# Start-up restructured: constant loads split over several semaphores, weight folding reordered around the first q/k product, and image 0's projections and spreads rearranged

A Trainium2 kernel in raw Bass, reviewed for correctness before it was run.

## The reference

~~~python
import numpy as np
import jax
import jax.numpy as jnp
def _softmax(x, axis=-1):
    return jax.nn.softmax(x, axis=axis)
def _gelu(x):
    return jax.nn.gelu(x, approximate=True)
def _silu(x):
    return jax.nn.silu(x)
def _sigmoid(x):
    return jax.nn.sigmoid(x)
def _layernorm(x, axis=-1, eps=1e-05):
    m = jnp.mean(x, axis=axis, keepdims=True)
    v = jnp.var(x, axis=axis, keepdims=True)
    return (x - m) / jnp.sqrt(v + eps)
def _scatter_add(tgt, idx, src, axis=0):
    return tgt.at[idx].add(src)
def _segment_sum(src, seg, n):
    return jax.ops.segment_sum(src, seg, n)
kernel_name = 'mk_vit_tower_postln_d1_tok_img256_r4_6442ec'
def setup_inputs(seed: int=0):
    np.random.seed(seed)
    _w = jnp.asarray
    def _rec_inputs():
        import jax
        import jax.numpy as jnp
        _rk = jax.random.key(seed)
        x = -0.000395706 + 0.999959 * jax.random.normal(jax.random.fold_in(_rk, 1), (32, 1, 224, 224), jnp.float32)
        return x
    x = _rec_inputs()
    def _L0_tok_setup():
        import jax, jax.numpy as jnp
        import numpy as np
        IMAGE_SIZE = 224
        PATCH_SIZE = 7
        EMBED_DIM = 64
        NUM_PATCHES = (IMAGE_SIZE // PATCH_SIZE) ** 2
        PATCH_DIM = PATCH_SIZE ** 2
        key = jax.random.key(seed)
        kx, kw, kb, kp = jax.random.split(key, 4)
        x = jax.random.normal(kx, (64, 1, IMAGE_SIZE, IMAGE_SIZE), dtype=jnp.float32)
        bound = 1.0 / np.sqrt(PATCH_DIM)
        W = jax.random.uniform(kw, (EMBED_DIM, PATCH_DIM), minval=-bound, maxval=bound, dtype=jnp.float32)
        b = jax.random.uniform(kb, (EMBED_DIM,), minval=-bound, maxval=bound, dtype=jnp.float32)
        pos = jax.random.uniform(kp, (1, NUM_PATCHES, EMBED_DIM), dtype=jnp.float32)
        return {'x': x, 'W': W, 'b': b, 'pos': pos}
    _L0_tok_all = _L0_tok_setup()
    _L0_tok_in = {k: v for k, v in _L0_tok_all.items() if k in ('W', 'b', 'pos')}
    del _L0_tok_all
    def _L0_attn_setup():
        import jax, jax.numpy as jnp
        import numpy as np
        import math
        B, S, D = (4, 1024, 64)
        key = jax.random.key(seed)
        ks = jax.random.split(key, 9)
        s = 1.0 / math.sqrt(D)
        return {'src': jax.random.normal(ks[0], (B, S, D), dtype=jnp.float32), 'Wq': jax.random.normal(ks[1], (D, D), dtype=jnp.float32) * s, 'bq': jax.random.normal(ks[2], (D,), dtype=jnp.float32) * s, 'Wk': jax.random.normal(ks[3], (D, D), dtype=jnp.float32) * s, 'bk': jax.random.normal(ks[4], (D,), dtype=jnp.float32) * s, 'Wv': jax.random.normal(ks[5], (D, D), dtype=jnp.float32) * s, 'bv': jax.random.normal(ks[6], (D,), dtype=jnp.float32) * s, 'Wo': jax.random.normal(ks[7], (D, D), dtype=jnp.float32) * s, 'bo': jax.random.normal(ks[8], (D,), dtype=jnp.float32) * s}
    _L0_attn_all = _L0_attn_setup()
    _L0_attn_in = {k: v for k, v in _L0_attn_all.items() if k in ('Wq', 'bq', 'Wk', 'bk', 'Wv', 'bv', 'Wo', 'bo')}
    del _L0_attn_all
    def _L0_ffn_setup():
        import math
        import jax, jax.numpy as jnp
        import numpy as np
        CAPACITY_FACTOR = 1.25
        key = jax.random.key(seed)
        ks = jax.random.split(key, 5)
        B, L, D, F, E = (8, 2048, 64, 256, 8)
        h = jax.random.normal(ks[0], (B, L, D), dtype=jnp.float32)
        gate_w = jax.random.normal(ks[1], (D, E), dtype=jnp.float32) * 0.02
        gate_b = jnp.zeros((E,), dtype=jnp.float32)
        w1 = jax.random.normal(ks[2], (E, D, F), dtype=jnp.float32) * (1.0 / math.sqrt(D))
        b1 = jnp.zeros((E, F), dtype=jnp.float32)
        w2 = jax.random.normal(ks[3], (E, F, D), dtype=jnp.float32) * (1.0 / math.sqrt(F))
        b2 = jnp.zeros((E, D), dtype=jnp.float32)
        return {'h': h, 'gate_w': gate_w, 'gate_b': gate_b, 'w1': w1, 'b1': b1, 'w2': w2, 'b2': b2}
    _L0_ffn_all = _L0_ffn_setup()
    _L0_ffn_in = {k: v for k, v in _L0_ffn_all.items() if k in ('gate_w', 'gate_b', 'w1', 'b1', 'w2', 'b2')}
    del _L0_ffn_all
    return {'x': x, 'L0_tok_W': _L0_tok_in['W'], 'L0_tok_b': _L0_tok_in['b'], 'L0_tok_pos': _L0_tok_in['pos'], 'L0_attn_Wq': _L0_attn_in['Wq'], 'L0_attn_bq': _L0_attn_in['bq'], 'L0_attn_Wk': _L0_attn_in['Wk'], 'L0_attn_bk': _L0_attn_in['bk'], 'L0_attn_Wv': _L0_attn_in['Wv'], 'L0_attn_bv': _L0_attn_in['bv'], 'L0_attn_Wo': _L0_attn_in['Wo'], 'L0_attn_bo': _L0_attn_in['bo'], 'L0_ffn_gate_w': _L0_ffn_in['gate_w'], 'L0_ffn_gate_b': _L0_ffn_in['gate_b'], 'L0_ffn_w1': _L0_ffn_in['w1'], 'L0_ffn_b1': _L0_ffn_in['b1'], 'L0_ffn_w2': _L0_ffn_in['w2'], 'L0_ffn_b2': _L0_ffn_in['b2']}
def reference(x, L0_tok_W, L0_tok_b, L0_tok_pos, L0_attn_Wq, L0_attn_bq, L0_attn_Wk, L0_attn_bk, L0_attn_Wv, L0_attn_bv, L0_attn_Wo, L0_attn_bo, L0_ffn_gate_w, L0_ffn_gate_b, L0_ffn_w1, L0_ffn_b1, L0_ffn_w2, L0_ffn_b2):
    import jax
    import jax.numpy as jnp
    def _L0_tok_ref(x, W, b, pos):
        import jax, jax.numpy as jnp
        import numpy as np
        IMAGE_SIZE = 224
        PATCH_SIZE = 7
        EMBED_DIM = 64
        NUM_PATCHES = (IMAGE_SIZE // PATCH_SIZE) ** 2
        PATCH_DIM = PATCH_SIZE ** 2
        B = x.shape[0]
        p = PATCH_SIZE
        n = IMAGE_SIZE // p
        patches = x.reshape(B, n, p, n, p).transpose(0, 1, 3, 2, 4).reshape(B, n * n, p * p)
        out = jnp.einsum('bnd,ed->bne', patches, W) + b + pos
        return out
    def _L0_attn_ref(src, Wq, bq, Wk, bk, Wv, bv, Wo, bo):
        import jax, jax.numpy as jnp
        import numpy as np
        import math
        B, S, D = (4, 1024, 64)
        q = src @ Wq.T + bq
        k = src @ Wk.T + bk
        v = src @ Wv.T + bv
        row_mask = (q[:, :, 0] != 0) & (k[:, :, 0] != 0)
        mask = row_mask[:, :, None]
        scale = 1.0 / math.sqrt(D)
        scores = jnp.einsum('bid,bjd->bij', q, k) * scale
        scores = jnp.where(mask, scores, jnp.float32(-1000000000.0))
        prob = jax.nn.softmax(scores, axis=-1)
        prob = jnp.where(mask, prob, 0.0)
        out = jnp.einsum('bij,bjd->bid', prob, v)
        return out @ Wo.T + bo
    def _L0_ffn_ref(h, gate_w, gate_b, w1, b1, w2, b2):
        import math
        import jax, jax.numpy as jnp
        import numpy as np
        CAPACITY_FACTOR = 1.25
        B, L, D = h.shape
        E = gate_w.shape[1]
        T = B * L
        C = max(1, math.ceil(CAPACITY_FACTOR * T / E))
        x = h.reshape(T, D)
        logits = x @ gate_w + gate_b
        probs = jax.nn.softmax(logits, axis=-1)
        idx = jnp.argmax(probs, axis=-1)
        prb = jnp.take_along_axis(probs, idx[:, None], axis=1)[:, 0]
        one_hot = jax.nn.one_hot(idx, E, dtype=jnp.float32)
        pos = (jnp.cumsum(one_hot, axis=0) * one_hot).sum(-1).astype(jnp.int32) - 1
        kept = pos < C
        pos_safe = jnp.where(kept, pos, C)
        buf = jnp.zeros((E, C, D), dtype=h.dtype).at[idx, pos_safe].set(x, mode='drop')
        hmid = jax.nn.relu(jnp.einsum('ecd,edf->ecf', buf, w1) + b1[:, None, :])
        ybuf = jnp.einsum('ecf,efd->ecd', hmid, w2) + b2[:, None, :]
        pos_g = jnp.minimum(pos, C - 1)
        y_tok = ybuf[idx, pos_g] * (prb * kept)[:, None]
        y = y_tok.reshape(B, L, D)
        y = jnp.nan_to_num(y, nan=0.0, posinf=10000.0, neginf=-10000.0)
        return y
    h = _L0_tok_ref(x, L0_tok_W, L0_tok_b, L0_tok_pos)
    h = _layernorm(h + _L0_attn_ref(h, L0_attn_Wq, L0_attn_bq, L0_attn_Wk, L0_attn_bk, L0_attn_Wv, L0_attn_bv, L0_attn_Wo, L0_attn_bo), axis=-1)
    h = _layernorm(h + _L0_ffn_ref(h, L0_ffn_gate_w, L0_ffn_gate_b, L0_ffn_w1, L0_ffn_b1, L0_ffn_w2, L0_ffn_b2), axis=-1)
    return h
_drawn_inputs = setup_inputs
def setup_inputs(seed=0):
    import zlib
    import numpy as np
    out = dict(_drawn_inputs(seed))
    spreads = {'L0_ffn_gate_b': (0.0, 0.1), 'L0_ffn_b1': (0.0, 0.8), 'L0_ffn_b2': (0.0, 0.8)}
    factors = {'L0_attn_bq': 4.446, 'L0_attn_bk': 8.0}
    for name, (base, spread) in spreads.items():
        noise = np.random.default_rng([zlib.crc32(name.encode()), seed]).standard_normal(out[name].shape)
        drawn = base * np.exp(spread * noise) if base else spread * noise
        out[name] = jnp.asarray(drawn.astype(out[name].dtype))
    for name, factor in factors.items():
        out[name] = (out[name] * factor).astype(out[name].dtype)
    return out
~~~

## The kernel before

This version passed the check below.

Parts that the change does not touch are left out, as marked.

~~~python
from contextlib import ExitStack
import numpy as np
import concourse.bass as bass
from concourse import mybir
F32 = mybir.dt.float32
F32R = mybir.dt.float32r
BF16 = mybir.dt.bfloat16
U32 = mybir.dt.uint32
ALU = mybir.AluOpType
ACT = mybir.ActivationFunctionType
AX = mybir.AxisListType
NB = 32
S = 1024
D = 64
PATCH = 49
P = 128
NT = S // P
T = NB * S
E = 8
FF = 256
CAP = -(-5 * T // (4 * E))
EPS = 1e-5
FAR = float(1 << 20)
FMAX = 3.4028235e38
ROW = D + 2
KTOK = D + 1 + PATCH
KA = D + 1
CG = D + E
GH = CG + 2
GP = D - 1 + GH
GT = CG + 1
HALF = 512
QT = HALF // P
HB = FF // P
W1C = FF + 1
W2C = HB * D + HB
UNIT = 256
LATE = NB - 2
KHK = 1
HIK = 1
UT = UNIT // P
PAIRS = 2
CT = PAIRS * UT
REGION = T + UNIT
DUMMY = E * REGION
SLOTS = DUMMY + UNIT
BIG = float(1 << 19)
PACK = 1 << 19
NC = (NB * S // UNIT + E) // 4
HOST = [*range(6, NB + 1)]
INSIDE = len(HOST)
# ... lines 52 to 58 left out
IMAGE = [image_of(c) for c in range(NC)]
TABLES = sorted(set(IMAGE))
TAKEN = [4 * IMAGE.count(n) for n in TABLES]
STARTS = [sum(TAKEN[:i]) for i in range(len(TABLES))]
UNITS = sum(TAKEN)
LEFT = max(TAKEN)
LAST = IMAGE.index(NB - 1)
NBUF = 5
NOUT = 4
WIDE = (P, P, 1, E, E, NT, E, E * E, LEFT, E, E + 1)
DEEP = (KTOK, D, D, D, E, 1, KA)
def build(nc, x, posT, wqk, wide, deep, w, out):
    slots = nc.dram_tensor("slots", (SLOTS, ROW), F32, kind="Internal").ap()
    with ExitStack() as ctx:
        def sb(name, shape, dt=F32):
            return ctx.enter_context(nc.sbuf_tensor(name, shape, dt))
        def ps(name, shape):
            return ctx.enter_context(nc.psum_tensor(name, shape, F32))
        def sem(name):
            return ctx.enter_context(nc.semaphore(name))
# ... lines 79 to 185 left out
        p_sm = ps("p_sm", [P, 2, HALF])
        p_st = ps("p_st", [P, 2, HALF])
        p_u = ps("p_u", [P, 2, HALF])
        def flat(t):
            return t[:, :, :].rearrange("p a b -> p (a b)")
        def tiles(t, w):
# ... lines 192 to 194 left out
        def per_token(ap, n):
            return ap.unsqueeze(2).broadcast_to([P, NT, n])
        def per_column_e(ap, n):
            return ap.unsqueeze(1).broadcast_to([P, n, E])
        def per_column(ap, n):
            return ap.unsqueeze(1).broadcast_to([P, NT, n])
        def unit_rows(at):
            return slots[bass.ds(at, UNIT), :].rearrange("(p j) w -> p j w", j=UT)
        out_rows = out.rearrange("b s d -> (b s) d")
        turned = tiles(p_misc, GT)
        p_pos = p_sm[:, 1, 0:NT * E].rearrange("p (j e) -> p j e", e=E)
        p_cnt = p_sm[:, 1, NT * E:NT * E + E]
        def banks(c):
            if c < INSIDE:
                return p_misc[:, 0, :], (p_misc, p_misc), p_misc[:, 0, :]
            return p_st[:, 0, :], (p_misc, p_u), p_sm[:, 0, :]
        def back_place(c):
            return p_misc[:, 1, :] if c < INSIDE and HOST[c] < NB else p_st[:, 1, :]
        def turned_back(c):
            return back_place(c).rearrange("p (j u d) -> p u j d", j=CT, d=D)
        w_loaded = sem("w_loaded")
        x_loaded = [sem(f"x_loaded{i}") for i in range(3)]
        spread_kh = [sem(f"spread_kh{i}") for i in range(2)]
        spread_hi = [sem(f"spread_hi{i}") for i in range(3)]
        spread_lo = [sem(f"spread_lo{i}") for i in range(3)]
        free_stored = sem("free_stored")
        table_step = sem("table_step")
        table_ready = sem("table_ready")
        scattered = [sem(f"scattered{i}") for i in range(2)]
        const_set = sem("const_set")
        pool_set = sem("pool_set")
        setup_v = sem("setup_v")
        setup_p = sem("setup_p")
        qk_done = sem("qk_done")
        qk_ready = sem("qk_ready")
        kh_ready = sem("kh_ready")
        dk_ready = sem("dk_ready")
        hi_ready = sem("hi_ready")
        lo_ready = sem("lo_ready")
        v_done = sem("v_done")
        v_ready = sem("v_ready")
        sm_done = sem("sm_done")
# ... lines 237 to 277 left out
        b_rs_ready = sem("b_rs_ready")
        b_o_ready = sem("b_o_ready")
        b_scattered = [sem(f"b_scattered{i}") for i in range(NOUT)]
        set_link = sem("set_link")
        pool_step = sem("pool_step")
        sd_ready = sem("sd_ready")
        last_rows_ready = sem("last_rows_ready")
        POOL_SET = 2
        GS = 13
        NW = 4
        def of_parity(n, p, per):
            return (per // 2) * n + per - (per // 2) * p
        def run_windows(step, rounds):
            for b in range(-2, NB + 2):
                step(b, b % 6, lambda k: (b + k) // 3, lambda k: 0 <= b + k < NB)
            rounds()
        def chunk_of(b):
            return HOST.index(b) if b in HOST else None
        def max_place(n, j):
            return p_st if isinstance(n, int) and n == 0 and j % 2 else p_sm
        def projected(n, r):
            return p_u if n == 0 and r == 0 else p_misc
        def after(eng, s, value):
            if not isinstance(value, int) or value > 0:
                eng.wait_ge(s, value)
        def wait_apart(eng, s, value):
            if not isinstance(value, int):
                value = eng.lower_val(value)
                eng.wait_ge(w_loaded, 16 * NW)
            if not isinstance(value, int) or value > 0:
                eng.wait_ge(s, value)
        PS = 1
        block = ctx.enter_context(nc.Block())
        @block.sync
        def _(sp):
            sp.dma_start(xt[KA:KTOK, 0, :], x[0, :, :]).then_inc(x_loaded[0], 16)
            for dst, src in ((c_deep[:, :], deep), (w_qk[:, :], wqk),
                             (xt[0:D, :, :], posT.unsqueeze(1).broadcast_to([D, 3, S])), (c_wide[:, :], wide)):
                sp.dma_start(dst, src).then_inc(w_loaded, 16)
            for n in (1, 2):
                sp.dma_start(xt[KA:KTOK, n, :], x[n, :, :]).then_inc(x_loaded[n], 16)
            def store_free_rows():
                sp.wait_ge(pool_set, POOL_SET)
                for e in range(E + 1):
                    sp.dma_start(unit_rows(e * REGION), free[:, :, :]).then_inc(free_stored, 16)
            def load_patches(n):
                sp.wait_ge(v_done, 2 * n - 4)
                sp.wait_ge(w_loaded, 16 * NW)
                sp.dma_start(xt[KA:KTOK, n % 3, :], x[n, :, :]).then_inc(x_loaded[n % 3], 16)
            def load_chunk(c):
                r = c % NBUF
                sp.wait_ge(table_ready, TABLES.index(IMAGE[c]) + 1)
                at, e = [], []
                for u in range(2 * PAIRS):
                    named = sp.value_load(tab[0:1, 2 * PAIRS * c + u:2 * PAIRS * c + u + 1], min_val=0,
                                          max_val=PACK * (E - 1) + DUMMY)
                    at.append((named & (PACK - 1)).with_bounds(min_val=0, max_val=DUMMY))
                    e.append((named >> 19).with_bounds(min_val=0, max_val=E - 1))
                def rows_in():
                    if c == 0:
                        sp.wait_ge(free_stored, 16 * (E + 1))
                    for p in range(2):
                        sp.wait_ge(scattered[p], 16 * NT * ((IMAGE[c] + 2 - p) // 2))
                    if c >= NBUF:
                        sp.wait_ge(b_u_ready, c - NBUF + 1)
                        sp.wait_ge(b_ix_ready, c - NBUF + 1)
                    for k in range(2 * PAIRS):
                        v, u = k // 2, k % 2
                        sp.dma_start(b_in[:, r, u, v * UT:(v + 1) * UT, :], unit_rows(at[k])).then_inc(c_loaded[r], 16)
                def weights_in():
                    if c >= NBUF:
                        sp.wait_ge(b_yT_ready, c - NBUF + 1)
                    for k in range(2 * PAIRS):
                        v, u = k // 2, k % 2
                        if c < INSIDE:
                            sp.wait_ge(st_done, NT * (HOST[c] - 1) + NT // 2 + 1 + k)
                        sp.dma_start(b_w[:, r, v, u, :], w[bass.ds(e[k], 1), :, :].rearrange("a k f -> (a k) f"))\
                            .then_inc(c_loaded[r], 16)
                if c < INSIDE:
                    rows_in()
                    weights_in()
                else:
                    weights_in()
                    rows_in()
            def spread_high(n):
                k, t = n % 2, n % 3
                sp.wait_ge(kh_ready, n + 1)
                sp.dma_start(kh[k][0:D, 0:HALF].bitcast(F32), kh[k][D:P, 0:HALF].bitcast(F32))\
                    .then_inc(spread_kh[k], 16)
                sp.wait_ge(hi_ready, n + 1)
                if n >= 3:
                    sp.wait_ge(st_done, NT * (n - 2))
                for dst, src in ((hx[t][D:P, :], hi[t][0:D, :]), (hx[t][0:D, :], hi[t][D:P, :])):
                    sp.dma_start(dst.bitcast(F32), src.bitcast(F32)).then_inc(spread_hi[t], 16)
            def spread_low(n):
                t = n % 3
                sp.wait_ge(lo_ready, n + 1)
                if n >= 3:
                    sp.wait_ge(st_done, NT * (n - 2))
                for dst, src in ((lx[t][0:D, :], lo[t][D:P, :]), (lx[t][D:P, HALF:S], lo[t][0:D, HALF:S])):
                    sp.dma_start(dst.bitcast(F32), src.bitcast(F32)).then_inc(spread_lo[t], 16)
            def step(b, c, third, has):
                par = c % 2
# ... lines 381 to 390 left out
            def rounds():
                for c in range(INSIDE, NC):
                    load_chunk(c)
            run_windows(step, rounds)
            for r in range(NOUT):
                missing = 16 * UT if r == (NC - 1) % NOUT else 0
                sp.wait_ge(b_scattered[r], 16 * NT * len(range(r, NC, NOUT)) - missing)
        @block.tensor
        def _(pe):
            pe.wait_ge(w_loaded, 16 * NW)
            pe.wait_ge(setup_v, 1)
            pe.matmul(p_misc[0:D, 0, 0:D], w_v[:, :], w_oTp[:, :], start=True, stop=True)
            pe.matmul(p_misc[0:D, 1, 0:E], c_centre[:, :], w_g[:, :], start=True, stop=True)
            pe.matmul(p_sm[0:D, 0, 0:1], w_oTp[:, :], w_bv[:, :], start=True, stop=True)\
                .then_inc(setup_p, 1)
            pe.wait_ge(setup_v, 2)
            pe.matmul(p_st[0:KA, 0, 0:CG], w_bl[:, :], w_cg[:, :], start=True, stop=True)
            pe.matmul(p_st[:, 1, 0:CG], w_lj[:, :], w_cg[:, :], start=True, stop=True)\
                .then_inc(setup_p, 1)
            pe.matmul(p_u[0:KTOK, 0, 0:2 * D], w_e[:, :], w_qk[:, :], start=True, stop=True)
            pe.wait_ge(setup_v, 3)
            pe.matmul(p_u[0:KTOK, 1, 0:GP], w_e[:, :], w_all[:, :], start=True, stop=True)\
                .then_inc(setup_p, 1)
            pe.wait_ge(setup_v, 4)
            def after_qk(n):
                pe.wait_ge(kh_ready, n + 1)
            def qk_product(n, p):
                pe.wait_ge(x_loaded[n % 3], 16 * (n // 3) + 16)
                if isinstance(n, int) and n == 1:
                    after_qk(0)
                after(pe, v_ready, 2 * n - 2)
                if chunk_of(n - 3) is not None:
                    pe.wait_ge(b_yT_ready, chunk_of(n - 3) + 1)
                for a in range(2):
                    last = pe.matmul(p_misc[:, a, :], w_qkx[:, :], xt[0:KTOK, n % 3, a * HALF:(a + 1) * HALF],
                                     start=True, stop=True)
                last.then_inc(qk_done, 1)
            def project(n, p, r, qk_next):
                if r == 0:
                    pe.wait_ge(x_loaded[n % 3], 16 * (n // 3) + 16)
                    if qk_next and n > 0:
                        after_qk(n + 1)
                    after(pe, t_ready, n - 1)
                    if chunk_of(n - 1) is not None:
                        pe.wait_ge(b_xT_ready, chunk_of(n - 1) + 1)
                    if chunk_of(n - 2) is not None:
                        pe.wait_ge(b_p_ready, chunk_of(n - 2) + 1)
                elif n == 0:
                    after_qk(1)
                else:
                    pe.wait_ge(v_ready, 2 * n + 1)
                    if chunk_of(n - 1) is not None:
                        pe.wait_ge(b_relu, 2 * PAIRS * HB * (chunk_of(n - 1) + 1))
                for j in range(4):
                    t = 4 * r + j
                    last = pe.matmul(projected(n, r)[:, j // 2, (j % 2) * GP:(j % 2 + 1) * GP],
                                     xt[0:KTOK, n % 3, t * P:(t + 1) * P], w_px[:, :], start=True, stop=True)
                last.then_inc(v_done, 1)
            def max_scores(n, j):
                t = n % 3
                if j == 0:
                    pe.wait_ge(spread_kh[n % 2], 16 * (n // 2) + 16)
                    pe.wait_ge(spread_hi[t], 32 * (n // 3) + 32)
                    after(pe, shift_ready, n)
                    after(pe, pos_read, n - 2)
                after(pe, max_done, j - 1 if n == 0 else NT * n + j)
                pe.matmul(max_place(n, j)[:, 0, :], hi[t][0:D, j * P:(j + 1) * P], kh[n % 2][0:D, 0:HALF],
                          start=True, stop=True)
                pe.matmul(max_place(n, j)[:, 1, :], hx[t][D:P, j * P:(j + 1) * P], kh[n % 2][D:P, HALF:S],
                          start=True, stop=True).then_inc(sm_done, 1)
            def max_turn(n, p):
                wait_apart(pe, max_done, NT * n + NT)
                pe.transpose(p_sm[:, 0, 0:P], mx[:, p, :], c_id[:, :]).then_inc(mt_done, 1)
            def scores(n, k):
                t = n % 3
                if k == 0:
                    pe.wait_ge(spread_lo[t], 32 * (n // 3) + 32)
                    pe.wait_ge(shift_ready, n + 1)
                after(pe, exp_done, NT * n + k)
                kt = slice((NT - 1 - k) * P, (NT - k) * P)
                for upper, lower in ((hi, hx), (lo, lx)):
                    first = k == 0 and upper is hi
                    pe.matmul(p_st[:, 0, :], hx[t][0:D, kt], upper[t][0:D, 0:HALF], start=first, stop=False,
                              skip_group_check=k > 0)
                    pe.matmul(p_st[:, 1, :], hi[t][D:P, kt], lower[t][D:P, HALF:S], start=first, stop=False,
                              skip_group_check=k > 0)
                pe.matmul(p_st[:, 0, :], lx[t][0:D, kt], hi[t][0:D, 0:HALF], start=False, stop=k > 0,
                          skip_group_check=k > 0)
                last = pe.matmul(p_st[:, 1, :], lo[t][D:P, kt], hx[t][D:P, HALF:S], start=False, stop=k > 0,
                          skip_group_check=k > 0)
                if k == 0:
                    pe.matmul(p_st[:, 0, :], ones_r[0:D, :], sh[0:D, :], start=False, stop=True)
                    last = pe.matmul(p_st[:, 1, :], ones_r[D:P, :], sh[D:P, :], start=False, stop=True)
                last.then_inc(st_done, 1)
            def weighted_sum(n, p, r, halves=(0, 1)):
                if r == 0:
# ... lines 487 to 489 left out
                for a in halves:
                    for k in (2 * r, 2 * r + 1):
                        c = D * (k % 2)
                        last = pe.matmul(p_u[c:c + D, a, :], vv[:, p, NT - 1 - k, :],
                                         pT[k % 4][:, a * HALF:(a + 1) * HALF],
                                         start=(r == 0), stop=(r == 3))
                if 1 in halves:
                    last.then_inc(pv_done, 1)
            def turn_sums(n, qk_next):
                pe.wait_ge(u_ready, n + 1)
                if qk_next:
# ... lines 501 to 505 left out
                for j in range(NT):
                    last = pe.matmul(p_misc[:, j // 4, (j % 4) * GT:(j % 4 + 1) * GT],
                                     uu[:, j * P:(j + 1) * P], w_j[:, :], start=True, stop=True)
                last.then_inc(turn_done, 1)
            def rows_turn(c):
                r = c % NBUF
# ... lines 512 to 519 left out
                for j in range(CT):
                    last = pe.transpose(banks(c)[0][:, j * P:(j + 1) * P], b_x[:, j, :], c_id[:, :])
                last.then_inc(b_t_done, 1)
            def turn_back(c):
                place = back_place(c)
# ... lines 525 to 527 left out
                for j in range(CT):
                    last = pe.transpose(place[:, j * P:(j + 1) * P], b_yT[:, j // UT, j % UT * P:(j % UT + 1) * P], c_id[:, :])
                last.then_inc(b_back_done, 1)
            def up(c, f):
                r, place = c % NBUF, banks(c)[1][f]
# ... lines 533 to 545 left out
                for v in range(PAIRS):
                    for u in range(2):
                        h = slice(u * D, (u + 1) * D)
                        pe.matmul(place[:, u, v * UNIT:(v + 1) * UNIT], b_w[h, r, v, u, f * P:(f + 1) * P],
                                  b_xT[h, v, :], start=True, stop=True).then_inc(b_h_done, 1)
            def down(c):
                r, place = c % NBUF, banks(c)[2]
# ... lines 553 to 559 left out
                for v in range(PAIRS):
                    for f in range(HB):
                        for u in range(2):
                            last = pe.matmul(place[u * D:(u + 1) * D, v * UNIT:(v + 1) * UNIT],
                                             b_w[:, r, v, u, W1C + f * D:W1C + (f + 1) * D], b_h[:, f, u, v, :],
                                             start=(f == 0), stop=(f == HB - 1))
                last.then_inc(b_y_done, 1)
            def positions(n):
                pe.wait_ge(oh_ready, n + 1)
                after(pe, tail_g, GS * n)
                pe.wait_ge(max_done, NT * min(n + 3, NB) if isinstance(n, int) else NT * n + 3 * NT)
                if n in TABLES:
                    pe.matmul(p_cnt, ones16[:, :], acc[:, :], start=True, stop=False)
                    pe.matmul(p_cnt, ones16[:, :], ohs[:, :], start=False, stop=True)
                pe.matmul(p_pos, ones16[:, :], per_column(acc[:, :], E), start=True, stop=False)
                for j in range(NT):
                    pe.matmul(p_pos[:, j:NT, :], id16[:, :],
                              oh[:, j, :].unsqueeze(1).broadcast_to([P, NT - j, E]),
                              start=False, stop=False, skip_group_check=j > 0)
                pe.matmul(p_pos, strict16[:, :], per_column(ohs[:, :], E), start=False, stop=True)\
                    .then_inc(pos_done, 1)
            def step(b, c, third, has):
                par = c % 2
                q = 1 - par
                if has(0):
                    max_turn(b, par)
                if has(-2) and b < NB:
                    positions(b - 2)
                if b == -1:
                    project(0, q, 0, True)
                if has(2):
                    qk_product(b + 2, par)
                m, back = chunk_of(b), chunk_of(b - 1)
                for k in range(NT):
                    if has(0):
                        scores(b, k)
                    if has(1):
                        max_scores(b + 1, k)
                    if has(-1):
                        if k == 0:
                            weighted_sum(b - 1, q, 3)
                        if k == 1:
                            turn_sums(b - 1, has(2))
                    if k == 2 and has(0):
                        weighted_sum(b, par, 0)
                    if m is not None and k == 2:
                        rows_turn(m)
                    if back is not None and b <= NB and k == 2:
                        pe.wait_ge(t_ready, min(b, NB))
                        turn_back(back)
                    if has(1) and (k == 6 or k == 3 and b >= 0):
                        project(b + 1, q, k // 6, has(2))
                    if m is not None and k in (4, 5):
                        up(m, k - 4)
                    if k == 4 and b == NB - 1 or k == 5 and b == NB:
                        positions(b - 1)
                    if m is not None and k == 7:
                        down(m)
                    if has(0):
                        if k in (4, 5):
                            weighted_sum(b, par, 1, (k - 4,))
                        if k == 7:
# ... lines 622 to 632 left out
                        rows_turn(c + 1)
                    down(c)
                turn_back(NC - 1)
            run_windows(step, rounds)
        @block.scalar
        def _(act):
            act.preload_act_table_set("natural_log_exp_and_others")
            act.wait_ge(const_set, 1)
            act.activation(b_sd[D:KA, 0:1], w_e[D:KA, D:KA], ACT.Copy)
            act.wait_ge(w_loaded, 16 * NW)
            act.wait_ge(setup_v, 4)
            def qk_copy(n):
                act.wait_ge(qk_done, n + 1)
                if n >= 1:
                    act.wait_ge(lo_ready, n)
                act.activation(qk[:, :], flat(p_misc), ACT.Copy).then_inc(qk_ready, 1)
            def k_high(n):
                act.wait_ge(dk_ready, n + 1)
                if n >= 2:
                    act.wait_ge(sm_done, NT * (n - 1))
                act.activation(kh[n % 2][D:P, :], flat(p_misc)[D:P, :], ACT.Copy).then_inc(kh_ready, 1)
            def qk_high(n):
                act.wait_ge(dk_ready, n + 1)
                if n >= 3:
                    act.wait_ge(st_done, NT * (n - 2))
                act.activation(hi[n % 3][:, :], qk[:, :], ACT.Copy).then_inc(hi_ready, 1)
            def v_copy(n, p, r):
                act.wait_ge(v_done, 2 * n + r + 1)
                if r == 0:
                    after(act, pv_done, 4 * n - 4)
                    after(act, uc_ready, n - 1)
                pv = projected(n, r)[:, :, 0:2 * GP].rearrange("p a (t c) -> p a t c", c=GP)
                t = slice(4 * r, 4 * r + 4)
                act.activation(vv[:, p, t, 0:D - 1].rearrange("p (a t) c -> p a t c", a=2),
                               pv[:, :, :, 0:D - 1], ACT.Copy)
                act.activation(hh[:, p, t, :].rearrange("p (a t) c -> p a t c", a=2),
                               pv[:, :, :, D - 1:GP], ACT.Copy).then_inc(v_ready, 1)
            def exponent(n, k):
                act.wait_ge(st_done, NT * n + k + 1)
                after(act, pv_done, 4 * n + k // 2 - 1)
                act.activation(pT[k % 4][:, :], flat(p_st), ACT.Exp).then_inc(exp_done, 1)
            def u_copy(n):
                act.wait_ge(pv_done, 4 * n + 4)
                after(act, turn_done, n)
                act.activation(uu[:, :], flat(p_u), ACT.Copy).then_inc(u_ready, 1)
            def square(n):
                act.wait_ge(uc_ready, n + 1)
# ... lines 680 to 716 left out
            def sums_copy(c):
# ... lines 718 to 721 left out
                for v in range(PAIRS):
                    for u in range(2):
                        h = slice(u * D, (u + 1) * D)
                        last = act.activation(b_yT[h, v, :], banks(c)[2][h, v * UNIT:(v + 1) * UNIT], ACT.Identity,
                                              bias=b_w[h, r, v, u, FF:W1C])
                last.then_inc(b_yT_ready, 1)
            def numbers(c):
                r, o = c % NBUF, c % NOUT
# ... lines 730 to 806 left out
                deviation(NC - 1)
            run_windows(step, rounds)
        @block.vector
        def _(dve):
            links = [1]
            def link(ins):
                links[0] += 1
                ins.then_inc(set_link, 1)
                dve.wait_ge(set_link, links[0])
            dve.memset(xt[D:KA, :, :], 1.0)
            dve.memset(w_all[:, :], 0.0)
            dve.memset(w_e[D:KA, :], 0.0).then_inc(set_link, 1)
            dve.wait_ge(set_link, 1)
            dve.memset(w_e[D:KA, D:KA], 1.0).then_inc(const_set, 1)
            dve.wait_ge(const_set, 1)
            dve.wait_ge(w_loaded, 16 * NW)
            dve.tensor_scalar(w_oTp[:, :], w_oT[:, :], w_oT[:, D - 1:D], None, ALU.subtract)\
                .then_inc(setup_v, 1)
            dve.tensor_copy(w_e[0:D, :], w_t[:, :])
            dve.tensor_copy(w_all[:, GP - 2:GP - 1], w_qk[:, 0:1])
            dve.tensor_copy(w_all[:, GP - 1:GP], w_qk[:, D:D + 1])
            dve.tensor_copy(w_j[:, GT - 1:GT], c_sum[:, :])
            dve.tensor_copy(w_cg[:, 0:D], c_centre[:, :])
            dve.tensor_copy(w_lj[:, 0:D], c_id[0:D, 0:D])
            link(dve.tensor_copy(w_lj[:, D:P], c_id[0:D, 0:D]))
            dve.wait_ge(setup_p, 1)
            dve.tensor_copy(w_all[0:D, 0:D - 1], p_misc[0:D, 0, 0:D - 1])
            dve.tensor_copy(w_cg[:, D:CG], p_misc[0:D, 1, 0:E])
            dve.tensor_copy(w_lj[:, D - 1:D], p_sm[0:D, 0, 0:1])
            dve.tensor_copy(w_lj[:, P - 1:P], p_sm[0:D, 0, 0:1]).then_inc(setup_v, 1)
            dve.wait_ge(setup_p, 2)
            dve.tensor_copy(w_all[:, D - 1:D - 1 + CG], p_st[0:KA, 0, 0:CG])
            dve.tensor_copy(w_j[:, 0:CG], p_st[:, 1, 0:CG]).then_inc(setup_v, 1)
            dve.wait_ge(setup_p, 3)
            dve.tensor_scalar(w_qkx[:, 0:D], p_u[0:KTOK, 0, 0:D], D ** -0.5, None, ALU.mult)
            dve.tensor_copy(w_qkx[:, D:2 * D], p_u[0:KTOK, 0, D:2 * D])
            dve.tensor_copy(w_px[:, :], p_u[0:KTOK, 1, 0:GP]).then_inc(setup_v, 1)
            dve.tensor_copy(id16[:, :], c_id[:, :])
            dve.tensor_copy(strict16[:, :], c_strict[:, :])
            dve.scalar_tensor_tensor(out=c_neg[:, :], in0=c_id[:, 0:QT], scalar=-1.0, in1=c_id[:, D:D + QT],
                                     op0=ALU.mult, op1=ALU.subtract)
            dve.memset(mx[:, :, :], 0.0)
            dve.memset(ones_r[:, :].bitcast(F32), 1.0)
            dve.memset(vv[:, :, :, D - 1:D], 1.0)
            dve.memset(ones16[:, :], 1.0)
            dve.memset(b_eps[:, :], EPS)
            dve.memset(t_s[:, E:E + 1], BIG)
            dve.memset(t_c[:, 0:1], 0.0)
            dve.memset(acc[:, :], 0.0).then_inc(const_set, 1)
            def key_steps(n):
                dve.wait_ge(qk_ready, n + 1)
                dve.tensor_tensor(qk[D:P, 0:S - P], qk[D:P, 0:S - P], flat(p_misc)[D:P, P:S], ALU.subtract)\
                    .then_inc(dk_ready, 1)
            def qk_low(n):
                dve.wait_ge(hi_ready, n + 1)
                if n >= 3:
                    dve.wait_ge(st_done, NT * (n - 2))
                dve.tensor_tensor(lo[n % 3][:, :], qk[:, :], hi[n % 3][:, :].bitcast(F32), ALU.subtract)\
                    .then_inc(lo_ready, 1)
            def row_max(n, p, j):
                dve.wait_ge(sm_done, NT * n + j + 1)
                if j == 0:
                    after(dve, mt_done, n - 1)
                at = D * (j // QT) + j % QT
                dve.tensor_reduce(mx[:, p, at:at + 1], flat(max_place(n, j)), AX.X, ALU.max).then_inc(max_done, 1)
            def shift(n, p):
                dve.wait_ge(mt_done, n + 1)
                after(dve, st_done, NT * n - NT + 1 if n else 0)
                dve.tensor_tensor(
                    sh[:, :].rearrange("p (b c) -> p b c", c=P),
                    p_sm[:, 0, 0:P].unsqueeze(1).broadcast_to([P, QT, P]),
                    c_neg[:, :].unsqueeze(2).broadcast_to([P, QT, P]), ALU.mult).then_inc(shift_ready, 1)
            TS = 3
            def attend(n, p):
# ... lines 881 to 885 left out
                after(dve, uc_ready, n)
                step(1, dve.reciprocal(rs[:, :].rearrange("p (a t) -> p a t", a=2), turned[:, :, :, GT - 1]))
                step(2, dve.scalar_tensor_tensor(out=mk[:, :], in0=hh[:, p, :, GH - 1], scalar=0.0,
                                                 in1=rs[:, :], op0=ALU.not_equal, op1=ALU.mult))
                step(3, dve.scalar_tensor_tensor(out=rm[:, :], in0=hh[:, p, :, GH - 2], scalar=0.0,
                                                 in1=mk[:, :], op0=ALU.not_equal, op1=ALU.mult))
                dve.tensor_tensor(four(tt[:, :, :]), turned[:, :, :, 0:CG],
                                  four(per_token(rm[:, :], CG)), ALU.mult).then_inc(t_ready, 1)
            def last_residual(n):
                dve.wait_ge(t_ready, n + 1)
# ... lines 896 to 972 left out
            def name_last(n):
# ... lines 974 to 982 left out
                dve.scalar_tensor_tensor(out=tab[:, at:at + k], in0=t_ex[:, 0:k], scalar=float(PACK),
                                         in1=t_rc[:, 0:k], op0=ALU.mult, op1=ALU.add).then_inc(table_ready, 1)
            def take_units(n):
                rows_taken = float(UNIT * TAKEN[TABLES.index(n)])
# ... lines 987 to 997 left out
            def slot_index(n, p):
# ... lines 999 to 1002 left out
                after(dve, scattered[p], of_parity(n - 2, p, 16 * NT) if n >= 2 else 0)
                dve.tensor_tensor(rows[:, p, :, D], kept[:, :], pr[:, :], ALU.mult).then_inc(prob_ready, 1)
                gate_step(n, 12, dve.tensor_copy(idx[:, p, :], si[:, :]))
                with nc.allow_low_precision("counts up to 256"):
# ... lines 1007 to 1036 left out
            def centre(c):
# ... lines 1038 to 1040 left out
                dve.scalar_tensor_tensor(out=b_c[:, :, :], in0=per_token(b_mu[:, :], D), scalar=-1.0 / D,
                                         in1=b_u[:, :, :], op0=ALU.mult, op1=ALU.add).then_inc(b_c_ready, 1)
            def sum_of_squares(c):
                dve.wait_ge(b_sq_ready, c + 1)
# ... lines 1045 to 1053 left out
            def late_step(n, q, back, done):
# ... lines 1055 to 1075 left out
                past_experts(n)
                if last:
                    name_last(n)
                else:
                    name_units(n)
                    take_units(n)
            def step(b, c, third, has):
                par = c % 2
                q = 1 - par
                m, back, done = [chunk_of(b - i) if b <= NB else None for i in range(3)]
                if has(1):
                    qk_low(b + 1)
# ... lines 1088 to 1090 left out
                    return
                if has(-2) and b < NB:
                    slot_read(b - 2)
                    probability(b - 2, par)
                    slot_index(b - 2, par)
                if b > LATE:
                    late_step(b - 1, q, back, done)
                    return
                for j in range(NT):
                    if j == 0 and has(2):
                        key_steps(b + 2)
                    if has(1):
                        row_max(b + 1, q, j)
                    if j == 1 and has(-1):
                        attend(b - 1, q)
                    if b - 3 in TABLES[:-1] and j == 1:
                        take_units(b - 3)
                    if b - 2 in TABLES[:-1]:
                        if j == 2:
# ... lines 1110 to 1121 left out
                    if has(-1):
                        if j == 3:
                            sum_squares(b - 1)
                        if j == (5 if m is None else 6):
                            gate_logits(b - 1)
                        if j == 6:
# ... lines 1128 to 1155 left out
        def _(pool):
            pool.memset(free[:, :, :], 0.0).then_inc(pool_set, 1)
            pool.wait_ge(pool_set, 1)
            pool.memset(free[:, :, D + 1:ROW], FAR).then_inc(pool_set, 1)
            pool.wait_ge(w_loaded, 16 * NW)
            pool.wait_ge(const_set, 2)
            for p in range(2):
# ... lines 1163 to 1240 left out
_INS = ["x", "posT", "wqk", "wide", "deep", "w"]
def kernel(x, L0_tok_W, L0_tok_b, L0_tok_pos, L0_attn_Wq, L0_attn_bq, L0_attn_Wk, L0_attn_bk, L0_attn_Wv,
# ... lines 1243 to 1283 left out
    for name in _INS:
        a = np.ascontiguousarray(arrays[name])
        given[f"in_{name}"] = a
        args.append(nc.dram_tensor(f"in_{name}", a.shape, mybir.dt.from_np(a.dtype), kind="ExternalInput").ap())
    out = nc.dram_tensor("out_0", (NB, S, D), F32, kind="ExternalOutput").ap()
# ... lines 1289 to 1292 left out
~~~

## The change

The change shortens the time before the first image's attention can start. The small folding weights and image 0's position rows get their own loads and semaphores, so the q/k weight is folded and image 0's q/k product issued before the wide constants and the other position copies arrive. Of the remaining folding, the part in `projections()` runs behind that product, with the first key differencing placed inside the vector engine's set-up. Image 0's first row-max product waits for only one half of its spread, and its second projection group is issued earlier in two parts.

~~~diff
--- before.py
+++ after.py
@@ -211,12 +211,15 @@
         def back_place(c):
             return p_misc[:, 1, :] if c < INSIDE and HOST[c] < NB else p_st[:, 1, :]
         def turned_back(c):
             return back_place(c).rearrange("p (j u d) -> p u j d", j=CT, d=D)
+        deep_loaded = sem("deep_loaded")
+        pos_loaded = sem("pos_loaded")
         w_loaded = sem("w_loaded")
         x_loaded = [sem(f"x_loaded{i}") for i in range(3)]
         spread_kh = [sem(f"spread_kh{i}") for i in range(2)]
         spread_hi = [sem(f"spread_hi{i}") for i in range(3)]
+        spread_first = sem("spread_first")
         spread_lo = [sem(f"spread_lo{i}") for i in range(3)]
         free_stored = sem("free_stored")
         table_step = sem("table_step")
         table_ready = sem("table_ready")
@@ -283,9 +286,9 @@
         sd_ready = sem("sd_ready")
         last_rows_ready = sem("last_rows_ready")
         POOL_SET = 2
         GS = 13
-        NW = 4
+        NW = 2
         def of_parity(n, p, per):
             return (per // 2) * n + per - (per // 2) * p
         def run_windows(step, rounds):
             for b in range(-2, NB + 2):
@@ -309,12 +312,14 @@
         PS = 1
         block = ctx.enter_context(nc.Block())
         @block.sync
         def _(sp):
+            sp.dma_start(c_deep[:, :], deep).then_inc(deep_loaded, 16)
+            sp.dma_start(w_qk[:, :], wqk).then_inc(deep_loaded, 16)
+            sp.dma_start(xt[0:D, 0, :], posT).then_inc(pos_loaded, 16)
             sp.dma_start(xt[KA:KTOK, 0, :], x[0, :, :]).then_inc(x_loaded[0], 16)
-            for dst, src in ((c_deep[:, :], deep), (w_qk[:, :], wqk),
-                             (xt[0:D, :, :], posT.unsqueeze(1).broadcast_to([D, 3, S])), (c_wide[:, :], wide)):
-                sp.dma_start(dst, src).then_inc(w_loaded, 16)
+            sp.dma_start(c_wide[:, :], wide).then_inc(w_loaded, 16)
+            sp.dma_start(xt[0:D, 1:3, :], posT.unsqueeze(1).broadcast_to([D, 2, S])).then_inc(w_loaded, 16)
             for n in (1, 2):
                 sp.dma_start(xt[KA:KTOK, n, :], x[n, :, :]).then_inc(x_loaded[n], 16)
             def store_free_rows():
                 sp.wait_ge(pool_set, POOL_SET)
@@ -366,10 +371,11 @@
                     .then_inc(spread_kh[k], 16)
                 sp.wait_ge(hi_ready, n + 1)
                 if n >= 3:
                     sp.wait_ge(st_done, NT * (n - 2))
-                for dst, src in ((hx[t][D:P, :], hi[t][0:D, :]), (hx[t][0:D, :], hi[t][D:P, :])):
-                    sp.dma_start(dst.bitcast(F32), src.bitcast(F32)).then_inc(spread_hi[t], 16)
+                sp.dma_start(hx[t][D:P, :].bitcast(F32), hi[t][0:D, :].bitcast(F32))\
+                    .then_inc(spread_first if n == 0 else spread_hi[t], 16)
+                sp.dma_start(hx[t][0:D, :].bitcast(F32), hi[t][D:P, :].bitcast(F32)).then_inc(spread_hi[t], 16)
             def spread_low(n):
                 t = n % 3
                 sp.wait_ge(lo_ready, n + 1)
                 if n >= 3:
@@ -396,26 +402,34 @@
                 missing = 16 * UT if r == (NC - 1) % NOUT else 0
                 sp.wait_ge(b_scattered[r], 16 * NT * len(range(r, NC, NOUT)) - missing)
         @block.tensor
         def _(pe):
-            pe.wait_ge(w_loaded, 16 * NW)
+            pe.wait_ge(deep_loaded, 32)
             pe.wait_ge(setup_v, 1)
-            pe.matmul(p_misc[0:D, 0, 0:D], w_v[:, :], w_oTp[:, :], start=True, stop=True)
-            pe.matmul(p_misc[0:D, 1, 0:E], c_centre[:, :], w_g[:, :], start=True, stop=True)
-            pe.matmul(p_sm[0:D, 0, 0:1], w_oTp[:, :], w_bv[:, :], start=True, stop=True)\
+            pe.matmul(p_u[0:KTOK, 0, 0:2 * D], w_e[:, :], w_qk[:, :], start=True, stop=True)\
                 .then_inc(setup_p, 1)
             pe.wait_ge(setup_v, 2)
-            pe.matmul(p_st[0:KA, 0, 0:CG], w_bl[:, :], w_cg[:, :], start=True, stop=True)
-            pe.matmul(p_st[:, 1, 0:CG], w_lj[:, :], w_cg[:, :], start=True, stop=True)\
+            pe.matmul(p_sm[0:D, 0, 0:D], w_v[:, :], w_oTp[:, :], start=True, stop=True)
+            pe.matmul(p_sm[0:D, 1, 0:E], c_centre[:, :], w_g[:, :], start=True, stop=True)
+            pe.matmul(p_st[0:D, 0, 0:1], w_oTp[:, :], w_bv[:, :], start=True, stop=True)\
                 .then_inc(setup_p, 1)
-            pe.matmul(p_u[0:KTOK, 0, 0:2 * D], w_e[:, :], w_qk[:, :], start=True, stop=True)
-            pe.wait_ge(setup_v, 3)
-            pe.matmul(p_u[0:KTOK, 1, 0:GP], w_e[:, :], w_all[:, :], start=True, stop=True)\
-                .then_inc(setup_p, 1)
-            pe.wait_ge(setup_v, 4)
+            def projections():
+                pe.wait_ge(setup_v, 4)
+                pe.matmul(p_st[0:KA, 0, 0:CG], w_bl[:, :], w_cg[:, :], start=True, stop=True)
+                pe.matmul(p_st[:, 1, 0:CG], w_lj[:, :], w_cg[:, :], start=True, stop=True)\
+                    .then_inc(setup_p, 1)
+                pe.wait_ge(setup_v, 5)
+                pe.matmul(p_u[0:KTOK, 1, 0:GP], w_e[:, :], w_all[:, :], start=True, stop=True)\
+                    .then_inc(setup_p, 1)
+                pe.wait_ge(setup_v, 6)
             def after_qk(n):
                 pe.wait_ge(kh_ready, n + 1)
             def qk_product(n, p):
+                if n == 0:
+                    pe.wait_ge(pos_loaded, 16)
+                    pe.wait_ge(setup_v, 3)
+                if n == 1:
+                    pe.wait_ge(w_loaded, 16 * NW)
                 pe.wait_ge(x_loaded[n % 3], 16 * (n // 3) + 16)
                 if isinstance(n, int) and n == 1:
                     after_qk(0)
                 after(pe, v_ready, 2 * n - 2)
@@ -424,9 +438,9 @@
                 for a in range(2):
                     last = pe.matmul(p_misc[:, a, :], w_qkx[:, :], xt[0:KTOK, n % 3, a * HALF:(a + 1) * HALF],
                                      start=True, stop=True)
                 last.then_inc(qk_done, 1)
-            def project(n, p, r, qk_next):
+            def project(n, p, r, qk_next, part=range(4)):
                 if r == 0:
                     pe.wait_ge(x_loaded[n % 3], 16 * (n // 3) + 16)
                     if qk_next and n > 0:
                         after_qk(n + 1)
@@ -440,18 +454,22 @@
                 else:
                     pe.wait_ge(v_ready, 2 * n + 1)
                     if chunk_of(n - 1) is not None:
                         pe.wait_ge(b_relu, 2 * PAIRS * HB * (chunk_of(n - 1) + 1))
-                for j in range(4):
+                for j in part:
                     t = 4 * r + j
                     last = pe.matmul(projected(n, r)[:, j // 2, (j % 2) * GP:(j % 2 + 1) * GP],
                                      xt[0:KTOK, n % 3, t * P:(t + 1) * P], w_px[:, :], start=True, stop=True)
-                last.then_inc(v_done, 1)
+                if 3 in part:
+                    last.then_inc(v_done, 1)
             def max_scores(n, j):
                 t = n % 3
                 if j == 0:
                     pe.wait_ge(spread_kh[n % 2], 16 * (n // 2) + 16)
-                    pe.wait_ge(spread_hi[t], 32 * (n // 3) + 32)
+                    if n == 0:
+                        pe.wait_ge(spread_first, 16)
+                    else:
+                        pe.wait_ge(spread_hi[t], 32 * (n // 3) + (16 if t == 0 else 32))
                     after(pe, shift_ready, n)
                     after(pe, pos_read, n - 2)
                 after(pe, max_done, j - 1 if n == 0 else NT * n + j)
                 pe.matmul(max_place(n, j)[:, 0, :], hi[t][0:D, j * P:(j + 1) * P], kh[n % 2][0:D, 0:HALF],
@@ -463,8 +481,10 @@
                 pe.transpose(p_sm[:, 0, 0:P], mx[:, p, :], c_id[:, :]).then_inc(mt_done, 1)
             def scores(n, k):
                 t = n % 3
                 if k == 0:
+                    if n == 0:
+                        pe.wait_ge(spread_hi[t], 16)
                     pe.wait_ge(spread_lo[t], 32 * (n // 3) + 32)
                     pe.wait_ge(shift_ready, n + 1)
                 after(pe, exp_done, NT * n + k)
                 kt = slice((NT - 1 - k) * P, (NT - k) * P)
@@ -585,8 +605,9 @@
                     max_turn(b, par)
                 if has(-2) and b < NB:
                     positions(b - 2)
                 if b == -1:
+                    projections()
                     project(0, q, 0, True)
                 if has(2):
                     qk_product(b + 2, par)
                 m, back = chunk_of(b), chunk_of(b - 1)
@@ -606,10 +627,12 @@
                         rows_turn(m)
                     if back is not None and b <= NB and k == 2:
                         pe.wait_ge(t_ready, min(b, NB))
                         turn_back(back)
-                    if has(1) and (k == 6 or k == 3 and b >= 0):
+                    if has(1) and b >= 0 and k in (3, 6):
                         project(b + 1, q, k // 6, has(2))
+                    if b == -1 and k in (2, 3):
+                        project(0, q, 1, True, range(2 * k - 4, 2 * k - 2))
                     if m is not None and k in (4, 5):
                         up(m, k - 4)
                     if k == 4 and b == NB - 1 or k == 5 and b == NB:
                         positions(b - 1)
@@ -638,10 +661,8 @@
         def _(act):
             act.preload_act_table_set("natural_log_exp_and_others")
             act.wait_ge(const_set, 1)
             act.activation(b_sd[D:KA, 0:1], w_e[D:KA, D:KA], ACT.Copy)
-            act.wait_ge(w_loaded, 16 * NW)
-            act.wait_ge(setup_v, 4)
             def qk_copy(n):
                 act.wait_ge(qk_done, n + 1)
                 if n >= 1:
                     act.wait_ge(lo_ready, n)
@@ -812,36 +833,44 @@
             def link(ins):
                 links[0] += 1
                 ins.then_inc(set_link, 1)
                 dve.wait_ge(set_link, links[0])
-            dve.memset(xt[D:KA, :, :], 1.0)
+            def key_steps(n):
+                dve.wait_ge(qk_ready, n + 1)
+                dve.tensor_tensor(qk[D:P, 0:S - P], qk[D:P, 0:S - P], flat(p_misc)[D:P, P:S], ALU.subtract)\
+                    .then_inc(dk_ready, 1)
             dve.memset(w_all[:, :], 0.0)
             dve.memset(w_e[D:KA, :], 0.0).then_inc(set_link, 1)
             dve.wait_ge(set_link, 1)
             dve.memset(w_e[D:KA, D:KA], 1.0).then_inc(const_set, 1)
+            dve.memset(xt[D:KA, 0, :], 1.0)
             dve.wait_ge(const_set, 1)
-            dve.wait_ge(w_loaded, 16 * NW)
+            dve.wait_ge(deep_loaded, 32)
+            dve.tensor_copy(w_e[0:D, :], w_t[:, :]).then_inc(setup_v, 1)
             dve.tensor_scalar(w_oTp[:, :], w_oT[:, :], w_oT[:, D - 1:D], None, ALU.subtract)\
                 .then_inc(setup_v, 1)
-            dve.tensor_copy(w_e[0:D, :], w_t[:, :])
             dve.tensor_copy(w_all[:, GP - 2:GP - 1], w_qk[:, 0:1])
             dve.tensor_copy(w_all[:, GP - 1:GP], w_qk[:, D:D + 1])
-            dve.tensor_copy(w_j[:, GT - 1:GT], c_sum[:, :])
             dve.tensor_copy(w_cg[:, 0:D], c_centre[:, :])
-            dve.tensor_copy(w_lj[:, 0:D], c_id[0:D, 0:D])
-            link(dve.tensor_copy(w_lj[:, D:P], c_id[0:D, 0:D]))
+            dve.tensor_copy(w_lj[:, 0:D], w_bl[:, 0:D])
+            link(dve.tensor_copy(w_lj[:, D:P], w_bl[:, 0:D]))
             dve.wait_ge(setup_p, 1)
-            dve.tensor_copy(w_all[0:D, 0:D - 1], p_misc[0:D, 0, 0:D - 1])
-            dve.tensor_copy(w_cg[:, D:CG], p_misc[0:D, 1, 0:E])
-            dve.tensor_copy(w_lj[:, D - 1:D], p_sm[0:D, 0, 0:1])
-            dve.tensor_copy(w_lj[:, P - 1:P], p_sm[0:D, 0, 0:1]).then_inc(setup_v, 1)
+            dve.tensor_scalar(w_qkx[:, 0:D], p_u[0:KTOK, 0, 0:D], D ** -0.5, None, ALU.mult)
+            dve.tensor_copy(w_qkx[:, D:2 * D], p_u[0:KTOK, 0, D:2 * D]).then_inc(setup_v, 1)
             dve.wait_ge(setup_p, 2)
+            dve.tensor_copy(w_all[0:D, 0:D - 1], p_sm[0:D, 0, 0:D - 1])
+            dve.tensor_copy(w_cg[:, D:CG], p_sm[0:D, 1, 0:E])
+            dve.tensor_copy(w_lj[:, D - 1:D], p_st[0:D, 0, 0:1])
+            dve.tensor_copy(w_lj[:, P - 1:P], p_st[0:D, 0, 0:1]).then_inc(setup_v, 1)
+            dve.memset(xt[D:KA, 1:3, :], 1.0)
+            dve.wait_ge(setup_p, 3)
             dve.tensor_copy(w_all[:, D - 1:D - 1 + CG], p_st[0:KA, 0, 0:CG])
             dve.tensor_copy(w_j[:, 0:CG], p_st[:, 1, 0:CG]).then_inc(setup_v, 1)
-            dve.wait_ge(setup_p, 3)
-            dve.tensor_scalar(w_qkx[:, 0:D], p_u[0:KTOK, 0, 0:D], D ** -0.5, None, ALU.mult)
-            dve.tensor_copy(w_qkx[:, D:2 * D], p_u[0:KTOK, 0, D:2 * D])
+            key_steps(0)
+            dve.wait_ge(setup_p, 4)
             dve.tensor_copy(w_px[:, :], p_u[0:KTOK, 1, 0:GP]).then_inc(setup_v, 1)
+            dve.wait_ge(w_loaded, 16 * NW)
+            dve.tensor_copy(w_j[:, GT - 1:GT], c_sum[:, :])
             dve.tensor_copy(id16[:, :], c_id[:, :])
             dve.tensor_copy(strict16[:, :], c_strict[:, :])
             dve.scalar_tensor_tensor(out=c_neg[:, :], in0=c_id[:, 0:QT], scalar=-1.0, in1=c_id[:, D:D + QT],
                                      op0=ALU.mult, op1=ALU.subtract)
@@ -852,12 +881,8 @@
             dve.memset(b_eps[:, :], EPS)
             dve.memset(t_s[:, E:E + 1], BIG)
             dve.memset(t_c[:, 0:1], 0.0)
             dve.memset(acc[:, :], 0.0).then_inc(const_set, 1)
-            def key_steps(n):
-                dve.wait_ge(qk_ready, n + 1)
-                dve.tensor_tensor(qk[D:P, 0:S - P], qk[D:P, 0:S - P], flat(p_misc)[D:P, P:S], ALU.subtract)\
-                    .then_inc(dk_ready, 1)
             def qk_low(n):
                 dve.wait_ge(hi_ready, n + 1)
                 if n >= 3:
                     dve.wait_ge(st_done, NT * (n - 2))
@@ -1096,9 +1121,9 @@
                 if b > LATE:
                     late_step(b - 1, q, back, done)
                     return
                 for j in range(NT):
-                    if j == 0 and has(2):
+                    if j == 0 and has(2) and b > -2:
                         key_steps(b + 2)
                     if has(1):
                         row_max(b + 1, q, j)
                     if j == 1 and has(-1):
~~~

## The check

The check is the build for the chip, then a run in the instruction-level simulator with its race detector on. The run must end, and the outputs must be finite and agree with the reference within bounds. The ways it can end:

A. it passes
B. a data race: two accesses to the same memory (SBUF, PSUM or DRAM) that nothing orders, a PSUM bank conflict among them
C. a semaphore race: a wait that different increments can meet, or an increment or clear that is not ordered with a wait and can change what the wait sees
D. deadlock or hang: instructions wait on each other for ever, whether the build finds the cycle, the simulator stops, or the run times out
E. NaN or inf turns up in an output or on the way
F. wrong values: finite, but they differ from the reference by more than the check allows
G. a read of memory that was never written or still holds another tile's data, or an access out of bounds
H. the build refuses the kernel: no space, an operand or instruction that the hardware rules do not allow, or a check of the builder such as low-precision accumulation
I. the chip stops the program with an error

## The review, before the run

**Load semaphores.** `deep_loaded` collects two loads and is waited on only at 32. `pos_loaded` collects one, waited on at 16. `w_loaded` now collects `c_wide` and `xt[0:D, 1:3, :]`, and `NW = 2` makes every wait 32. No wait settles for a partial sum. Every loaded constant the vector engine reads before its `w_loaded` wait comes from `c_deep` or `w_qk`. The `c_id` copies became `w_bl[:, 0:D]`, and `c_sum` moved behind the wait. Pool waits for `w_loaded` and `const_set` 2; the second comes after the vector engine's `deep_loaded` wait.

**Is `w_bl[:, 0:D]` a valid stand-in for the identity?** The host code is not shown. Rows 0 to 63 of `w_bl.T @ w_cg` become the residual part of `w_all`, so they must equal `w_cg`. `w_lj` is used only against the same `w_cg`, so any block correct there is correct here.

**`setup_v` and `setup_p`.**
- `setup_v`: 1 is `w_e`, 2 `w_oTp`, 3 `w_qkx`, 4 `w_cg`/`w_lj`, 5 `w_all`/`w_j`, 6 `w_px`.
- `setup_p`: 1 is the q/k fold, 2 the three small products, 3 the `p_st` pair, 4 `p_u` bank 1.
- TensorE waits 1, 2, then 3 inside `qk_product(0)`, then 4, 5, 6 in `projections()`. Each wait covers the operands of the next matmul.

**Cycle check.** The vector engine's `key_steps(0)` sits between `setup_v` 5 and `setup_p` 4. It needs `qk_ready` 1, hence `qk_done` 1 from `qk_product(0)`. That runs in window b = -2, before `projections()`, and, loads apart, needs only `setup_v` 3. The later loop skips window -2 with `b > -2`, so `dk_ready` still rises once per image.

**PSUM reuse.**
- `p_misc` has no set-up writer now. `qk_product(1)` still waits for `kh_ready` 1, which follows the scalar and vector reads.
- `p_st[0:D, 0, 0:1]` is read before `setup_v` 4, and `projections()` rewrites that bank after it.
- `p_u` bank 0 is read before `setup_v` 3 and bank 1 before `setup_v` 6. `project(0, q, 0, True)` comes after both.
- `p_sm` and `p_st` are drained before `max_scores(0, ·)`.
- No two engines meet in a bank.

**`xt` rows.** Buffer 0's ones row precedes `setup_v` 1 in vector order. The memset of `xt[D:KA, 1:3, :]` precedes `setup_v` 5, which TensorE waits for before `qk_product(1)`. The position rows of buffers 1 and 2 are covered by `w_loaded` in that call.

**Spread counts, the least trusted place.** Image 0 gives 16 to `spread_first` and 16 to `spread_hi[0]`. Later images with t = 0 give 32, so after image 3 the total is 48 and after image 6 it is 80. The wait `32 * (n // 3) + 16` gives 48 and 80. For t = 1 and 2 the first wait is 32 and the next 64, unchanged.
- `max_scores(0)` reads only `hx[0][D:P]`, covered by `spread_first`. `hx[0][0:D]` is first read in `scores(0, 0)`, which waits for 16.
- Image 3's spread waits for `st_done` 8, so it cannot meet that earlier wait. The same chain protects `hi[0]` from being overwritten under the second copy.

**Split projection.** k = 2 issues j = 0, 1 into `p_misc` bank 0. k = 3 issues j = 2, 3 into bank 1, and only that part increments `v_done`, so image 0 still adds 2. Both parts wait for `kh_ready` 2. That depends on `key_steps(1)`, which precedes `row_max(0, 0)`, and on the scalar engine, whose first-image `k_high` has no score wait. TensorE cannot block itself at k = 2.

**Scalar engine without its start waits.** `qk_copy(0)` is ordered by `qk_done`, `v_copy(0, ·)` by `v_done`. `b_eps` was written after the old `setup_v` 4, so the removed wait never ordered it.

**`w_j[:, GT - 1]`.** It is now written after `setup_v` 6. `turn_sums(0)` runs at b = 1, after TensorE has waited for `max_done` increments that follow the copy in vector order.

**Numerics.** The arithmetic, dtypes and shapes are the same.

What stays open is hidden scalar, pool and sync code that might have leaned on the removed waits.

Chances: A 89%, B 4%, C 1%, D 2%, E 0.5%, F 1.5%, G 1%, H 0.8%, I 0.2%.
Forecast: A.

## The result

The version passed the check. It also gave the right result on a Trainium2 chip.

## Which parts matter

Each of these was run through the same check:

- the change without its part at lines 448 to 467 (from `last.then_inc(v_done, 1)`) of the kernel before: deadlocked ("DeadlockException: Deadlock detected! / simulate(): machine quiescent with 54 timeline(s) still parked — deadlock: /   core 0 I-10159: parked on SemWait { wait: SyncWait { sync_type: semaphore, id: 130, ant_name: Some("v_done"), wait_mode: sem_ge_imm, wait_value: Some(2), wait_reg: None }, receive_overhead_ns: 8 }")
- the change without its part at lines 816 to 1100 (from `dve.memset(xt[D:KA, :, :], 1.0)`) of the kernel before: failed with a data race ("RaceCondition: Single-core race (core 0) / READ(w_e) without proper synchronization with prior op WRITE(w_e) which is DVE instruction #6, but this READ is only synchronized with DVE instructions through #5. / Prior Instruction I-13140 : DVE TensorCopy out=[dt.float32@w_e_set:[[114, 64], [1, 114]]] in=[dt.float32@c_deep_set:[[380, 64], [1, 114]]] ")

## Why

The version passes, and a left-out-part run bears on each of two places; the rest is read from the code.

**Spread counts.** `spread_high(0)` now sends its first copy to `spread_first` and only its second to `spread_hi[0]`.
- That semaphore therefore totals 16 after image 0, 48 after image 3 and 80 after image 6. The wait `32 * (n // 3) + (16 if t == 0 else 32)` asks for 48 and 80, and for 32 and 64 when t is 1 or 2.
- With lines 448 to 467 left out, TensorE again waits for `spread_hi[0]` at 32 in `max_scores(0, 0)`, window -1, k = 0. In code order this comes before `project(0, q, 1, ...)` at k = 2 and before `scores(0, ·)` in window 0.
- Only `spread_high(3)` can supply the missing 16. It first waits for `st_done` 8, which the `scores(0, ·)` calls raise, so TensorE waits for its own later work.
- The printed wait for `v_done` 2 fits. One increment came from `project(0, q, 0, True)`, and the second lies behind the parked wait. `v_copy(0, ·, 1)` and `load_patches(3)` both wait for 2; the message does not say which was printed.

**Order of the set-up steps.** TensorE's first matmul now reads `w_e` and `w_qk` after `pe.wait_ge(setup_v, 1)`. So the first increment must come no earlier than the completion of `dve.tensor_copy(w_e[0:D, :], w_t[:, :])`, and in the new version it rides on that copy.
- With the vector part left out, it rides on the `w_oTp` subtraction. Counting the old set-up instructions gives four memsets, that subtraction as #5 and the `w_e` copy as #6.
- The race message says the same: a WRITE by #6, a READ ordered only through #5.

**Early q/k product.** `qk_product(0)` writes `p_misc` after `setup_v` 3. The vector engine reads the small folded products only between 3 and 4, so the two of them that stood in `p_misc` had to leave it. They went to `p_sm`, and the third moved from `p_sm` to `p_st`. Left in `p_misc`, the two could be overwritten before being read (not run).

**`key_steps(0)` inside the set-up.** It waits for `qk_ready` 1. That needs `qk_product(0)` in window -2, before `projections()`; loads apart, that call needs only `setup_v` 3. The vector engine has already issued `setup_v` 5, so no cycle forms. Without `b > -2`, image 0 would be differenced twice and `dk_ready` would run one ahead (not run).

**Split projection.** Only the part holding j = 3 raises `v_done`, so image 0 still adds two. An unconditional increment would let `v_copy(0, ·, 1)` start when only bank 0 of `p_misc` is written (not run by itself). Both parts wait for `kh_ready` 2, after the last read of `qk_product(1)`'s result.

**The other half of the spread.** `scores(0, 0)` reads `hx[0][0:D]`, and its new `pe.wait_ge(spread_hi[t], 16)` orders that read. `spread_lo` counts other copies. Dropping this line alone was not run.

**Loads.** `deep_loaded` is waited on at 32, `pos_loaded` at 16 and `w_loaded` at 32, each the full total. The DMA: Bandwidth & Descriptors page of the Trainium skill says that only the full count shows the data has landed.

**Not settled.** Each left-out part held several edits and shows only the first failure. So the `v_done` guard, the new `scores` wait, the bank moves and `b > -2` have no separate run. That `w_bl[:, 0:D]` can replace `c_id` rests on the correct results, because the host code is not printed.

## On a chip

The version was also right on a Trainium2 chip, though nothing shown says how many runs or inputs that covered. The DMA: Bandwidth & Descriptors page of the Trainium skill describes waits below the full count passing too early, and by the code the new load and spread waits ask for full totals.

## The review in hindsight

The forecast of A was right. The deciding step was the spread arithmetic under "Spread counts, the least trusted place": it gave totals of 48 and 80 for buffer 0 and matched them with `32 * (n // 3) + 16`. The run without lines 448 to 467, which restores the old count, deadlocked, so the distrust was well placed.

The second left-out-part run bears out the start of the `setup_v` list ("1 is `w_e`, 2 `w_oTp`"). The old vector order puts `w_oTp` first and races on `w_e`. The review also saw that `scores(0, 0)` has its own wait and that image 3's increments cannot satisfy it early.

One step was thin. For the earlier `project(0, q, 1, ...)` the review relied on the scalar engine, "whose first-image `k_high` has no score wait". The wait is for `kh_ready` 2, so the call that matters is `k_high(1)`. The guard `if n >= 2` spares that one too, but `qk_copy(1)` before it waits for `lo_ready` 1, hence `qk_low(0)`, which the review did not follow. In window -1 `qk_low(0)` stands ahead of the `key_steps(1)` loop; the scalar engine's own order is not printed, but the version ran to the end, so the conclusion holds.

## What to carry to other kernels

When one of several increments on a shared semaphore moves to a new semaphore for one trip only, recompute every later threshold on the old one: here the old count waited for an increment that only the waiter's own later work could release. When the order of consumers in a set-up chain changes, list which instruction carries each increment and check that it completes the operand the next consumer reads. The run that kept the old producer order raced on `w_e` for exactly that reason.
